# A change to a kernel

A Trainium2 kernel in raw Bass. Each change is traced through the code before it is run; then its result is given, and at the end why.

## The inputs

From the reference program:

~~~python
kernel_name = 'mk_gnn_resnorm_d4_gnn_r8_07f14a'
~~~

The reference program's inputs, by name, type and shape:

~~~text
x: float32 [12500, 64]
src: int32 [200000]
dst: int32 [200000]
edge_weight: float32 [200000]
edge_weight1: float32 [200000, 1]
L0_gnn_W1: float32 [64, 128]
L0_gnn_b1: float32 [128]
L0_gnn_W2: float32 [128, 64]
L0_gnn_b2: float32 [64]
L0_gnn_W3: float32 [64, 128]
L0_gnn_b3: float32 [128]
L0_gnn_W4: float32 [128, 64]
L0_gnn_b4: float32 [64]
L1_gnn_W1: float32 [128, 128]
L1_gnn_b1: float32 [128]
L1_gnn_Wt: float32 [1, 128]
L1_gnn_bt: float32 [128]
L1_gnn_W2: float32 [128, 128]
L1_gnn_b2: float32 [128]
L2_gnn_W1: float32 [64, 64]
L2_gnn_b1: float32 [64]
L2_gnn_W2: float32 [64, 64]
L2_gnn_b2: float32 [64]
L2_gnn_Wl: float32 [64, 64]
L2_gnn_bl: float32 [64]
L3_gnn_W1: float32 [3, 64, 64]
L3_gnn_b1: float32 [3, 64]
L3_gnn_gamma: float32 [3, 64]
L3_gnn_beta: float32 [3, 64]
L3_gnn_W2: float32 [3, 64, 64]
L3_gnn_b2: float32 [3, 64]
~~~

## The kernel

This version passes the check below. Parts that the changes do not touch are left out, as marked.

~~~python
from contextlib import ExitStack
import concourse.bass as bass
from concourse import mybir
ALU = mybir.AluOpType
ACT = mybir.ActivationFunctionType
AX = mybir.AxisListType
F32 = mybir.dt.float32
BF16 = mybir.dt.bfloat16
I32 = mybir.dt.int32
U32 = mybir.dt.uint32
P = 128
N = 12500
E = 200000
F = 64
H = 128
J = -(-N // P)
NPAD = J * P
U = 14
S = 4
T = -(-E // (P * S * U)) * S * U
G = T // U
EPAD = T * P
PAD_NODE = NPAD - 1
C = 7
NC = J // C
U1 = 8
K1 = 4
G1 = T // U1
TURNS = G // S
PARTS = [7, 4, 2, 1]
PART_OF = [q for q, n in enumerate(PARTS) for _ in range(n)]
TURNS1 = G1 // 2
CTURNS = NC // 2
CW = C * P // 2
KIND = ["wide", "narrow", "wide_skip", "residual", "conv", "conv_out", "gin", "gin", "gin"]
PHASES = len(KIND)
LN_AFTER = {3: 1, 5: 3, 8: 4}
ZERO_ROW = EPAD
ZERO_PHASES = (1, 2)
ZW = T * H // (G * len(ZERO_PHASES))
BN_PARTS = 25
BN_LEN = N // BN_PARTS
LN_EPS = 1e-5
BN_EPS = 1e-5
assert U % 2 == 0
assert sum(PARTS) == U
assert BN_PARTS * BN_LEN == N and BN_LEN <= 512
assert NC * C == J and NC % 2 == 0 and G % S == 0 and S % 2 == 0 and G1 % 2 == 0 and G1 * U1 == T and PAD_NODE >= N
assert U1 % K1 == 0 and G == NC * 2 * S and K1 == S
assert ZW * G * len(ZERO_PHASES) == T * H and ZW <= C * H
class Tally:
    def __init__(self, sem):
        self.sem, self.base, self.n = sem, 0, 0
    def up(self, ins, by=1):
        ins.then_inc(self.sem, by)
        self.n += by
        return ins
    def value(self):
        return self.base + self.n
    def enter(self, i, per_turn):
        self.start, self.per_turn = self.base + self.n, per_turn
        self.base, self.n = self.start + i * per_turn, 0
    def leave(self, turns):
        assert self.n == self.per_turn, (self.n, self.per_turn)
        self.base, self.n = self.start + turns * self.per_turn, 0
def gnn_program(nc, x_nodes, src_cols, dst_cols, weight_cols, time_cols, src_row, first_row, before, weights, out):
    with ExitStack() as ctx:
        def sb(name, shape, dt=F32):
            return ctx.enter_context(nc.sbuf_tensor(name, shape, dt))[:]
        def psum(name, shape):
            return ctx.enter_context(nc.psum_tensor(name, shape, F32))[:]
        def sem(name):
            return ctx.enter_context(nc.semaphore(name))
        table = nc.dram_tensor("table", (NPAD, F), F32).ap()
        partial = nc.dram_tensor("partial", (EPAD + P, F), F32).ap()
        table_v = table.rearrange("(p j) f -> p (j f)", p=P)
        partial_v = partial[0:EPAD, :].rearrange("(p t) f -> p (t f)", p=P)
        table_s = nc.dram_tensor("table_s", (NPAD, H), F32).ap()
        table_t = nc.dram_tensor("table_t", (NPAD, H), F32).ap()
        fill_t = nc.dram_tensor("fill_t", (EPAD, H), F32).ap()
        fill_v = fill_t.rearrange("(p t) f -> p (t f)", p=P)
        partial1 = nc.dram_tensor("partial1", (EPAD + P, H), F32).ap()
        partial1_v = partial1[0:EPAD, :].rearrange("(p t) f -> p (t f)", p=P)
        by_src = [nc.dram_tensor("by_src%d" % u, (NPAD, H), F32).ap() for u in range(K1)]
        by_src_v = [a.rearrange("(p j) f -> p (j f)", p=P) for a in by_src]
        in_order = {"src_cols": nc.dram_tensor("sorted_src_cols", (P, T), I32).ap(),
                    "src_row": nc.dram_tensor("sorted_src_row", (T, P), I32).ap(),
                    "time_cols": nc.dram_tensor("sorted_time_cols", (P, T), F32).ap()}
        dst_line = nc.dram_tensor("sorted_dst", (P, T), I32).ap()
        moved = [nc.dram_tensor("moved%d" % d, (EPAD, 4), F32).ap() for d in range(2)]
# ... lines 91 to 94 left out
        own = sb("own", [P, J * F])
        big = sb("big", [P, NPAD])
        edge_w = sb("edge_w", [P, T])
        src_idx_pad = sb("src_idx", [P, T + S * U], U32)
        src_idx = src_idx_pad[:, 0:T]
        mask_pad = sb("mask", [P, T + S * U])
        mask = mask_pad[:, 0:T]
        mask_g = sb("mask_g", [P, S, U])
        mask1_g = sb("mask1_g", [P, 2, U1])
        t_last = sb("t_last", [P, H])
        rows = sb("rows", [P, S, U * F])
        idx = sb("idx", [P, S, U], U32)
        node_idx = sb("node_idx", [P, J + 2 * C], U32)
        node_pos = sb("node_pos", [P, J], U32)
        nidx = sb("nidx", [P, 2, C], U32)
        agg = sb("agg", [P, 2, C * F])
        z = sb("z", [P, 2, C * F])
        tmp = sb("tmp", [P, C * F])
        zT = sb("zT", [F, C * P])
        hT = sb("hT", [P, C * P])
        bent = [hT[0:F, :], zT[:]]
# ... lines 116 to 150 left out
        HOT = U * P
# ... lines 152 to 179 left out
        W = {}
# ... lines 181 to 191 left out
        deg_ready = sem("deg_ready")
        cum_ready = sem("cum_ready")
        root_ready = sem("root_ready")
        root_in = sem("root_in")
        own_ready = sem("own_ready")
        table_out = sem("table_out")
        idx_ready = sem("idx_ready")
        pool_go = sem("pool_go")
        rows_in = [[sem("rows_in%d_%d" % (s, q)) for q in range(len(PARTS))] for s in range(S)]
        summed = sem("summed")
        stored = [sem("stored%d" % s) for s in range(S)]
        carry_turned = sem("carry_turned")
        carry_in = sem("carry_in")
        carry_added = sem("carry_added")
        nidx_ready = sem("nidx_ready")
        agg_in = [sem("agg_in0"), sem("agg_in1")]
        z_ready = sem("z_ready")
        z_turned = sem("z_turned")
        zT_ready = sem("zT_ready")
# ... lines 211 to 246 left out
        MATS = {0: (W["W1"][0], W["b1"][0], W["W2"][0]), 2: (W["W3"][0], W["b3"][0], W["W4"][0])}
# ... lines 248 to 251 left out
        TURNED = sorted(MATS)
        AHEAD = {"wide": 2, "wide_skip": 1, "conv": 2, "conv_out": 2}
        AHEAD_TWO = [k for k in TURNED if AHEAD.get(KIND[k]) == 2]
        HT_EXTRA = {k: NC * max(0, k - 6) for k in TURNED}
        LOADS = [(x_cur[:], x_nodes), (dst_i, dst_cols), (src_i, src_cols), (edge_w, weight_cols), (before_c, before),
                 (first_b, first_row.partition_broadcast(P))]
        for name, (t, ap, kind) in W.items():
            LOADS.append((t[:], ap.partition_broadcast(P) if kind == "row" else ap))
        def if_unsorted(eng):
            eng.wait_ge(flag_ready, 1)
            return eng.If(eng.value_load(sort_flag[0:1, 0:1], min_val=0, max_val=1) > 0)
        @block.sync
        def _(sp):
            for dst, source in LOADS:
                sp.dma_start(dst, source).then_inc(inputs_in, 16)
            for name, source in (("src_cols", src_cols), ("src_row", src_row), ("time_cols", time_cols)):
                sp.dma_start(in_order[name], source).then_inc(copies_in, 16)
            with if_unsorted(sp):
                sp.dma_start(time_i, time_cols).then_inc(cols_in, 16)
                for d in range(2):
                    sp.wait_ge(edge_moved, 16 * T * (d + 1))
                    by_edge = "(t p) q -> p t q" if d == 0 else "(p t) q -> p t q"
                    sp.dma_start(edges, moved[d].rearrange(by_edge, p=P)).then_inc(edges_in, 16)
                sp.wait_ge(unpacked, 1)
# ... lines 276 to 280 left out
                    sp.dma_start(dst_line, dst_i).then_inc(lines_out, 16)
                    sp.wait_ge(lines_out, 64)
                    sp.dma_start(before_c[1:P, :], dst_line[0:P - 1, T - 1:T]).then_inc(again_in, 16)
                    sp.dma_start(first_b, dst_line[:, 0].partition_broadcast(P)).then_inc(again_in, 16)
            sp.wait_ge(zero_made, 1)
            sp.dma_start(partial[EPAD:EPAD + P, :], zeros[:, 0:F]).then_inc(zero_in, 16)
            sp.dma_start(partial1[EPAD:EPAD + P, :], zeros[:, 0:H]).then_inc(zero_in, 16)
            for s in range(S):
                sp.sem_inc(stored[s], 16)
            def store_table(k):
                with sp.Fori(0, NC) as c:
                    sp.wait_ge(own_ready, c + NC * k + 1)
                    sp.dma_start(table_v[:, bass.ds(c * (C * F), C * F)], own[:, bass.ds(c * (C * F), C * F)]).then_inc(table_out, 16)
            def layer1():
                for h in range(2):
                    sp.sem_inc(s_out[h], 16)
                with sp.Fori(0, CTURNS) as i:
                    for h in range(2):
                        c = i * 2 + h
                        at = bass.ds(c * (C * H), C * H)
                        sp.wait_ge(new_s_ready, c + 1)
                        sp.dma_start(table_s.rearrange("(p j) f -> p (j f)", p=P)[:, at], new_s[:, h]).then_inc(s_out[h], 16)
                        sp.wait_ge(new_t_ready, c + 1)
                        sp.dma_start(table_t.rearrange("(p j) f -> p (j f)", p=P)[:, at], new_t[:, h]).then_inc(t_saved[h], 16)
                for h in range(2):
                    sp.wait_ge(s_out[h], 16 * CTURNS + 16)
                    sp.wait_ge(t_saved[h], 16 * CTURNS)
                    sp.wait_ge(t_out[h], 16 * C * CTURNS)
                sp.wait_ge(copies_in, 48)
                for h in range(2):
                    sp.sem_inc(stored1[h], 16)
                def load_group(m, h):
                    at = bass.ds(m * U1, U1)
                    sp.wait_ge(edge_free1, m + 1)
                    sp.dma_start(time_c[:, h, :], in_order["time_cols"][:, at]).then_inc(edge_in[h], 16)
                    sp.dma_start(src_c[:, h, :], in_order["src_cols"][:, at]).then_inc(edge_in[h], 16)
                    sp.dma_start(src_b[:, h, :], in_order["src_row"].rearrange("t p -> (t p)")[bass.ds(m * (U1 * P), U1 * P)]
                                 .partition_broadcast(P)).then_inc(edge_in[h], 16)
                    sp.dma_start(rows_t[:, h], fill_v[:, bass.ds(m * W1G, W1G)]).then_inc(edge_in[h], 16)
                def store_group(m, h):
                    sp.wait_ge(summed1, m + 1)
                    sp.dma_start(partial1_v[:, bass.ds(m * W1G, W1G)], sums1[:, h]).then_inc(stored1[h], 16)
                for h in range(2):
                    load_group(h, h)
                with sp.Fori(0, TURNS1 - 1) as i:
                    for h in range(2):
                        load_group(i * 2 + (h + 2), h)
                        store_group(i * 2 + h, h)
                for h in range(2):
                    store_group(2 * (TURNS1 - 1) + h, h)
                for h in range(2):
                    sp.wait_ge(stored1[h], TURNS1 * 16 + 16)
                for u in range(K1):
                    sp.wait_ge(added[u], 16 * U1 // K1 * G1)
                with sp.Fori(0, CTURNS) as i:
                    for h in range(2):
                        c = i * 2 + h
                        sp.wait_ge(parts_free, c + 1)
                        for u in range(K1):
                            sp.dma_start(both_parts[:, h, u, :], by_src_v[u][:, bass.ds(c * (C * H), C * H)]).then_inc(parts_in[h], 16)
            for k in range(PHASES):
                if k == 4:
                    layer1()
                store_table(k)
                each = 2 * S
                with sp.Fori(0, G // each) as i:
                    for q in range(each):
                        n = i * each + q
                        s = q % S
                        sp.wait_ge(summed, n + (G * k + S + 1))
                        sp.dma_start(partial_v[:, bass.ds(n * (U * F), U * F)], rows[:, s]).then_inc(stored[s], 16)
                        if k in ZERO_PHASES:
                            sp.dma_start(fill_v[:, bass.ds((n + ZERO_PHASES.index(k) * G) * ZW, ZW)],
                                         zeros[:, 0:ZW]).then_inc(fill_zeroed, 16)
                        if k == 3 and q % 2:
                            sp.dma_start(by_src_v[q // 2][:, bass.ds(i * (C * H), C * H)], zeros[:, 0:C * H]).then_inc(zeroed, 16)
            with sp.Fori(0, NC) as c:
                at = bass.ds(c * (C * F), C * F)
                sp.wait_ge(result_ready, c + 1)
                sp.dma_start(out[:, at], x_cur[:, at]).then_inc(result_out, 16)
            sp.wait_ge(result_out, 16 * NC)
            sp.wait_ge(inputs_in, 16 * len(LOADS))
            sp.wait_ge(copies_in, 48)
            sp.wait_ge(zero_in, 32)
            sp.wait_ge(zeroed, 16 * NC * K1)
            sp.wait_ge(fill_zeroed, 16 * G * len(ZERO_PHASES))
            sp.wait_ge(table_out, 16 * NC * PHASES)
            for s in range(S):
                sp.wait_ge(stored[s], 16 * TURNS * PHASES + 16)
        @block.gpsimd
        def _(pool):
# ... lines 372 to 377 left out
                        pool.wait_ge(rank_ready, t + (T * d + 1))
                        pool.sem_inc(pool_go, 1)
                        pool.indirect_dma_start(
                            out=moved[d], out_offset=bass.IndirectOffsetOnAxis(ap=move_idx, axis=0),
                            in_=moving, in_offset=None).then_inc(edge_moved, 16)
                        pool.wait_ge(edge_moved, t * 16 + (16 * T * d + 16))
                        pool.sem_inc(edge_free, 1)
            def gather_edges(k):
                pool.wait_ge(table_out, 16 * NC * (k + 1))
                with pool.Fori(0, TURNS) as i:
                    for s in range(S):
                        n = (i + TURNS * k) * S + s
                        pool.wait_ge(idx_ready, n + 1)
                        pool.wait_ge(stored[s], (i + TURNS * k) * 16 + 16)
                        pool.wait_ge(summed, n + 2)
                        pool.sem_inc(pool_go, 1)
                        for u in range(U):
                            pool.indirect_dma_start(
                                out=rows[:, s, u * F:(u + 1) * F], out_offset=None, in_=table,
                                in_offset=bass.IndirectOffsetOnAxis(ap=idx[:, s, u:u + 1], axis=0),
                            ).then_inc(rows_in[s][PART_OF[u]], 16)
            def add_carries(k):
                for s in range(S):
                    pool.wait_ge(stored[s], 16 * TURNS * (k + 1) + 16)
                pool.wait_ge(zero_in, 32)
                pool.wait_ge(carry_in, k + 1)
                pool.indirect_dma_start(
                    out=partial, out_offset=bass.IndirectOffsetOnAxis(ap=carry_idx, axis=0),
                    in_=carry_rows[:, 0:F], in_offset=None, compute_op=ALU.add,
                ).then_inc(carry_added, 16)
                pool.wait_ge(carry_added, 16 * (k + 1))
            def gather_nodes(k):
                with pool.Fori(0, CTURNS) as i:
                    for h in range(2):
                        pool.wait_ge(nidx_ready, (i + (CTURNS + 1) * k) * 2 + h + 1)
                        pool.sem_inc(pool_go, 1)
                        for c in range(C):
                            pool.indirect_dma_start(
                                out=agg[:, h, c * F:(c + 1) * F], out_offset=None, in_=partial,
                                in_offset=bass.IndirectOffsetOnAxis(ap=nidx[:, h, c:c + 1], axis=0),
                            ).then_inc(agg_in[h], 16)
            def layer1():
                def gather(m, h):
                    pool.wait_ge(idx1_ready, m + 1)
                    pool.sem_inc(pool_go, 1)
                    for u in range(U1):
                        pool.indirect_dma_start(
                            out=rows_s[:, h, u * H:(u + 1) * H], out_offset=None, in_=table_s,
                            in_offset=bass.IndirectOffsetOnAxis(ap=idx1[:, h, u:u + 1], axis=0),
                        ).then_inc(rows1_in[h], 16)
# ... lines 428 to 444 left out
                def place_targets(m, h):
                    pool.wait_ge(pos_ready, m + 1)
                    pool.wait_ge(new_t_ready, m + 1)
                    pool.sem_inc(pool_go, 1)
                    for c in range(C):
                        pool.indirect_dma_start(
                            out=fill_t, out_offset=bass.IndirectOffsetOnAxis(ap=nidx[:, h, c:c + 1], axis=0),
                            in_=new_t[:, h, c * H:(c + 1) * H], in_offset=None,
                            bounds_check=EPAD - 1, oob_is_err=False,
                        ).then_inc(t_out[h], 16)
                pool.wait_ge(fill_zeroed, 16 * G * len(ZERO_PHASES))
                pool.wait_ge(zeroed, 16 * NC * K1)
                pool.sem_inc(t_free, 2)
# ... lines 458 to 510 left out
        def _(pe):
# ... lines 512 to 531 left out
            def clear(counts):
                pe.matmul(counts, zero_lo, zero_hi, start=True, stop=False, skip_group_check=True)
            def close(counts):
                return pe.matmul(counts, zero_lo, zero_hi, start=False, stop=True, skip_group_check=True)
            def count(counts, h):
                for u in range(U):
                    ins = pe.matmul(counts, hot_lo[:, h, u // 2, :, u % 2], hot_hi[:, h, u // 2, :, u % 2], start=False, stop=False, skip_group_check=True)
                return ins
# ... lines 540 to 552 left out
            def count_sources():
                clear(src_counts)
                pe.sem_inc(count_used, 2)
                with pe.Fori(0, G // 2) as i:
                    for h in range(2):
                        pe.wait_ge(count_ready, i * 2 + h + 1)
                        pe.sem_inc(pe_go, 1)
                        count(src_counts, h).then_inc(count_used, 1)
                close(src_counts).then_inc(src_counted, 1)
            def chain_carries(k):
                pe.wait_ge(summed, G * (k + 1) + S)
                pe.matmul(ps_last[:, 0, 0:F], chain, rows[:, S - 1, (U - 1) * F:U * F], start=True, stop=True).then_inc(carry_turned, 1)
            def transform_nodes(k):
                first, _, second = MATS[k]
                wide = first.shape[1]
                gin = KIND[k] == "gin"
                done = NC * TURNED.index(k)
                def turn(c, h):
                    pe.wait_ge(z_ready, c + (done + 1))
                    pe.sem_inc(pe_go, 1)
                    for b in range(C):
                        ins = pe.transpose(ps_main[0:F, b // 4, (b % 4) * P:(b % 4 + 1) * P],
                                           z[:, h, b * F:(b + 1) * F], ident[:])
                    ins.then_inc(z_turned, 1)
                def widen(c):
                    pe.wait_ge(zT_ready, c + (done + 1))
                    pe.sem_inc(pe_go, 1)
                    for b in range(2):
                        ins = pe.matmul(ps_main[0:wide, 2 + b, 0:CW], first, zT[:, b * CW:(b + 1) * CW],
                                        start=True, stop=True)
                    ins.then_inc(h_done, 1)
                def project(c, h):
                    if KIND[k] == "wide_skip":
                        pe.wait_ge(skip_ready, c + 1)
                    else:
                        pe.wait_ge(hT_ready, c + (done + HT_EXTRA[k] + 1))
                    pe.sem_inc(pe_go, 1)
                    for b in range(C):
                        ins = pe.matmul(ps_out[:, h, b * F:(b + 1) * F], hT[0:wide, b * P:(b + 1) * P], second,
                                        start=True, stop=True)
                    ins.then_inc(o_done, 1)
# ... lines 594 to 654 left out
                def merge_hidden(m, h):
                    pe.wait_ge(hid_ready, m + 1)
                    pe.wait_ge(same_ready, m + 1)
                    pe.sem_inc(pe_go, 1)
                    for u in range(U1):
                        ins = pe.matmul(ps_main[:, 2 * h + u // 4, (u % 4) * H:(u % 4 + 1) * H], same[:, h, u],
                                        hid[:, h, u * H:(u + 1) * H], start=True, stop=True)
                    ins.then_inc(group1_done, 1)
# ... lines 663 to 697 left out
                    transform_nodes(k)
                if k == 3:
                    layer1()
        @block.scalar
        def _(act):
            with if_unsorted(act):
                act.sem_inc(act_go, 1)
            act.wait_ge(root_ready, 1)
            nc.scalar.activation(dinv[:], small[:, 0], ACT.Sqrt).then_inc(root_in, 1)
            def take_carries(k):
                act.wait_ge(carry_turned, k + 1)
                nc.scalar.copy(carry_rows[:, 0:F], ps_last[:, 0, 0:F]).then_inc(carry_in, 1)
            def bend_nodes(k):
                first, bias, _ = MATS[k]
                wide = first.shape[1]
                kind = KIND[k]
                bend = ACT.Identity if kind in ("conv_out", "gin") else ACT.Relu
                done = NC * TURNED.index(k)
                def take_turned(c):
                    act.wait_ge(z_turned, c + (done + 1))
                    act.sem_inc(act_go, 1)
                    nc.scalar.copy(zT[:, 0:512], ps_main[0:F, 0])
                    nc.scalar.copy(zT[:, 512:C * P], ps_main[0:F, 1, 0:C * P - 512]).then_inc(zT_ready, 1)
                def bend_block(c):
                    act.wait_ge(h_done, c + (done + 1))
                    act.sem_inc(act_go, 1)
                    if kind != "gin":
                        for b in range(2):
                            ins = nc.scalar.activation(hT[0:wide, b * CW:(b + 1) * CW],
                                                       ps_main[0:wide, 2 + b, 0:CW], bend, bias=bias)
                    if kind in ("gin", "wide"):
                        for b in range(2):
                            ins = nc.scalar.activation(big[0:wide, bass.ds(c * (C * P) + b * CW, CW)],
                                                       ps_main[0:wide, 2 + b, 0:CW], bend, bias=bias)
                    ins.then_inc(hT_ready, 1)
                if kind == "gin":
                    with act.Fori(0, NC) as c:
                        take_turned(c)
                        bend_block(c)
                else:
                    take_turned(0)
                    with act.Fori(0, NC - 1) as c:
                        bend_block(c)
                        take_turned(c + 1)
                    bend_block(NC - 1)
                if kind == "gin":
                    act.wait_ge(bn_var, k - 5)
                    nc.scalar.activation(bn[:, 3:4], bn[:, 2:3], ACT.Sqrt).then_inc(bn_root, 1)
                    act.wait_ge(bn_ready, k - 5)
                    with act.Fori(0, CTURNS) as i:
                        for h in range(2):
                            c = i * 2 + h
                            act.wait_ge(o_done, c + (NC * TURNED.index(k) - 1))
                            act.sem_inc(act_go, 1)
                            nc.scalar.activation(bent[h], big[0:F, bass.ds(c * (C * P), C * P)], ACT.Relu,
                                                 bias=bn[:, 5:6], scale=bn[:, 4:5]).then_inc(hT_ready, 1)
            def root(n):
                act.wait_ge(ln_var, n)
                nc.scalar.activation(small[:, 3], small[:, 2], ACT.Sqrt).then_inc(ln_root, 1)
            def layer1():
                def turn_features(m):
                    act.wait_ge(x_turned, m + 1)
                    act.sem_inc(act_go, 1)
                    nc.scalar.copy(zT[:, 0:512], ps_out[0:F, 0])
                    nc.scalar.copy(zT[:, 512:C * P], ps_out[0:F, 1, 0:C * P - 512]).then_inc(xT_ready, 1)
                def take_targets(m, h):
                    act.wait_ge(st_done, m + 1)
                    act.wait_ge(t_free, m + 1)
                    act.sem_inc(act_go, 1)
                    nc.scalar.copy(new_t[:, h, 0:512], ps_main[:, 2])
                    nc.scalar.copy(new_t[:, h, 512:C * H], ps_main[:, 3, 0:C * H - 512]).then_inc(new_t_ready, 1)
                with act.Fori(0, CTURNS) as i:
                    for h in range(2):
                        turn_features(i * 2 + h)
                        take_targets(i * 2 + h, h)
                def bend_hidden(m, h):
                    act.wait_ge(time_ready, m + 1)
                    act.sem_inc(act_go, 1)
                    nc.scalar.activation(t_emb, t_emb, ACT.Silu).then_inc(t_ready, 1)
                    act.wait_ge(arg_ready, m + 1)
                    act.wait_ge(group1_done, m + 1)
                    act.sem_inc(act_go, 1)
                    nc.scalar.activation(hid[:, h], arg, ACT.Silu).then_inc(hid_ready, 1)
                def take_merged(m, h):
                    act.wait_ge(group1_done, m + 3)
                    act.wait_ge(added_free, m + 1)
                    act.sem_inc(act_go, 1)
                    nc.scalar.copy(merged[:, h, 0:512], ps_main[:, 2 * h])
                    nc.scalar.copy(merged[:, h, 512:1024], ps_main[:, 2 * h + 1]).then_inc(merged_out, 1)
                last = G1 - 1
                bend_hidden(0, 0)
                with act.Fori(0, TURNS1 - 1) as i:
                    for h in range(2):
                        bend_hidden(i * 2 + (h + 1), 1 - h)
                        take_merged(i * 2 + h, h)
                bend_hidden(last, 1)
                take_merged(last - 1, 0)
                take_merged(last, 1)
                act.wait_ge(carry1_turned, 1)
                nc.scalar.copy(carry_rows, ps_last[:, 0, 0:H]).then_inc(carry1_in, 1)
                for u in range(K1):
                    act.wait_ge(added[u], 16 * U1 // K1 * G1)
                act.sem_inc(parts_free, 2)
                with act.Fori(0, NC) as c:
                    act.wait_ge(sd_turned, c + 2)
                    for b, (start, end) in enumerate(((0, 512), (512, C * P))):
                        nc.scalar.copy(hT[:, start:end], ps_main[:, b, 0:end - start])
                        ins = nc.scalar.copy(dT[:, start:end], ps_main[:, 2 + b, 0:end - start])
                    ins.then_inc(sd_ready, 1)
            for k in range(PHASES):
                take_carries(k)
                if k in MATS:
                    bend_nodes(k)
                if k in LN_AFTER:
                    root(LN_AFTER[k])
                if k == 3:
                    layer1()
                    root(2)
        @block.vector
        def _(v):
            tt, ts = nc.vector.tensor_tensor, nc.vector.tensor_scalar
            step = v_step
            def settle():
                v.wait_ge(step.sem, step.value())
            def per_node(t, j0, n=C):
                return t[:, bass.ds(j0, n)].unsqueeze(2).to_broadcast([P, n, F])
            def split(t):
                return t.rearrange("p (j f) -> p j f", f=F)
            def sort_edges():
                def then(ins):
                    s_step.up(ins)
                    v.wait_ge(s_step.sem, s_step.value())
                def tile_hot(t):
                    v.wait_ge(digit_used, s_used[0])
                    v.sem_inc(v_go, 1)
                    then(nc.vector.tensor_copy(digit_col, digit[:, bass.ds(t, 1)]))
                    ts(digit_hot, iota_f, digit_col, None, ALU.is_equal).then_inc(digit_ready, 1)
                v.wait_ge(cols_in, 16)
                for q, source in enumerate((src_i, dst_i, edge_w, time_i)):
                    then(nc.vector.tensor_copy(edges[:, :, q], source))
                for d in range(2):
# ... lines 839 to 888 left out
            step.up(ts(upper[:], iota_f[:], part_f[:], None, ALU.is_gt))
            v.wait_ge(inputs_in, 16 * len(LOADS))
            step.up(tt(col_f[:, 1:T], dst_i[:, 1:T], dst_i[:, 0:T - 1], ALU.is_lt))
            step.up(tt(col_f[:, 0:1], dst_i[:, 0:1], before_c, ALU.is_lt))
# ... lines 893 to 898 left out
            def parts(source, lo, hi):
                step.up(ts(col_i, source, P - 1, None, ALU.bitwise_and))
                settle()
                step.up(nc.vector.tensor_copy(lo, col_i))
                settle()
                step.up(ts(col_i, source, 7, None, ALU.logical_shift_right))
                settle()
                step.up(nc.vector.tensor_copy(hi, col_i))
                settle()
            parts(dst_i, dst_lo, dst_hi)
            v.sem_inc(keys_ready, 1)
            def hot(target, key, at, width):
                shape = [P, target.shape[1], width, 2]
                return tt(target, iota_pair[:, 0:width].unsqueeze(1).to_broadcast(shape),
                          key[:, at].rearrange("p (v w) -> p v w", w=2).unsqueeze(2).to_broadcast(shape), ALU.is_equal)
# ... lines 914 to 935 left out
            for s in range(S):
                step.up(nc.vector.tensor_copy(mask_g[:, s], mask[:, s * U:(s + 1) * U]))
                nc.vector.tensor_copy(idx[:, s], src_idx[:, s * U:(s + 1) * U]).then_inc(idx_ready, 1)
            v.sem_inc(summed, S)
            v.wait_ge(counted, 1)
# ... lines 941 to 970 left out
            def make_table(kind, chunk, c):
                if kind == "scaled":
                    tt(split(own[:, chunk]), split(x_cur[:, chunk]), per_node(dinv, c * C), ALU.mult).then_inc(own_ready, 1)
                else:
                    nc.vector.tensor_copy(own[:, chunk], x_cur[:, chunk]).then_inc(own_ready, 1)
            CENTER_STEPS = 5
            def center(c):
                def on():
                    settle()
                    v.sem_inc(v_go, 1)
# ... lines 981 to 983 left out
                on()
                step.up(ts(small[:, 1][:, nodes], small[:, 0][:, nodes], 1.0 / F, None, ALU.mult))
                on()
                step.up(tt(split(own[:, at]), split(x_cur[:, at]), per_node(small[:, 1], c * C), ALU.subtract))
                on()
                step.up(tt(tmp[:], own[:, at], own[:, at], ALU.mult))
                on()
                step.up(nc.vector.tensor_reduce(small[:, 0][:, nodes], split(tmp[:]), AX.X, ALU.add))
            def add_runs(k, weighted):
                if k > 0:
                    v.wait_ge(carry_turned, k)
                step.up(nc.vector.memset(rows[:, S - 1, (U - 1) * F:U * F], 0.0))
                settle()
                with v.Fori(0, TURNS) as i:
                    step.enter(i, S * (U + 1 + weighted * len(PARTS)))
                    for s in range(S):
                        n = (i + TURNS * k) * S + s
                        if k == 0:
                            v.wait_ge(count_used, n + 1)
                            v.sem_inc(v_go, 1)
                        for u in range(U):
                            q = PART_OF[u]
                            if u == 0 or PART_OF[u - 1] != q:
                                n_in = PARTS[q]
                                v.wait_ge(rows_in[s][q], (i + TURNS * k) * (16 * n_in) + 16 * n_in)
                                v.sem_inc(v_go, 1)
                                if weighted:
                                    fresh = rows[:, s, u * F:(u + n_in) * F].rearrange("p (u f) -> p u f", f=F)
                                    weight = edge_w[:, bass.ds((i * S + s) * U + u, n_in)].unsqueeze(2).to_broadcast([P, n_in, F])
                                    step.up(tt(fresh, fresh, weight, ALU.mult))
                            before = rows[:, s, (u - 1) * F:u * F] if u else rows[:, (s - 1) % S, (U - 1) * F:U * F]
                            settle()
                            v.sem_inc(v_go, 1)
                            step.up(nc.vector.scalar_tensor_tensor(
                                rows[:, s, u * F:(u + 1) * F], before, mask_g[:, s, u:u + 1],
                                rows[:, s, u * F:(u + 1) * F], ALU.mult, ALU.add))
                            if k == 0:
                                pair, at = slice(u // 2, u // 2 + 1), bass.ds(n * U + u // 2 * 2, 2)
                                if u % 2 == 0:
                                    hot(hot_lo[:, s % 2, pair], src_lo, at, P)
                                else:
                                    ins = hot(hot_hi[:, s % 2, pair], src_hi, at, J)
                                    if u == U - 1:
                                        ins.then_inc(count_ready, 1)
                        settle()
                        v.sem_inc(summed, 1)
                        ahead = bass.ds((i * S + (s + S)) * U, U)
                        nc.vector.tensor_copy(idx[:, s], src_idx_pad[:, ahead]).then_inc(idx_ready, 1)
                        step.up(nc.vector.tensor_copy(mask_g[:, s], mask_pad[:, ahead]))
                    step.leave(TURNS)
                settle()
            def finish_nodes(k):
                kind = KIND[k]
                per = {"wide": 1, "wide_skip": 1, "narrow": 3, "residual": 5 + CENTER_STEPS, "conv": 1, "conv_out": 3 + CENTER_STEPS, "gin": 0}[kind]
                for h in range(2):
                    nc.vector.tensor_copy(nidx[:, h], node_idx[:, h * C:(h + 1) * C]).then_inc(nidx_ready, 1)
                done = NC * TURNED.index(k) if k in MATS else 0
                def take_sums(c, h, turn, free=False, first=False):
                    chunk = bass.ds(c * (C * F), C * F)
                    v.wait_ge(agg_in[h], (turn + CTURNS * k) * (16 * C) + 16 * C)
                    v.sem_inc(v_go, 1)
                    if not free:
                        v.wait_ge(z_turned, c + (done - 1))
                        v.sem_inc(v_go, 1)
                    if kind == "gin":
                        tt(z[:, h], agg[:, h], own[:, chunk], ALU.add).then_inc(z_ready, 1)
                    else:
                        if kind in AHEAD:
                            settle()
# ... lines 1053 to 1057 left out
                        v.sem_inc(v_go, 1)
                        ins = tt(split(z[:, h]), split(tmp[:]), per_node(dinv, c * C), ALU.mult)
                        if k in MATS:
                            ins.then_inc(z_ready, 1)
                        else:
                            step.up(ins)
                    nc.vector.tensor_copy(nidx[:, h], node_idx[:, bass.ds(c * C + 2 * C, C)]).then_inc(nidx_ready, 1)
                def finish(c, h, last_taken=None):
                    chunk = bass.ds(c * (C * F), C * F)
                    if kind in ("narrow", "residual"):
# ... lines 1068 to 1073 left out
                        if kind == "narrow":
                            nc.vector.scalar_tensor_tensor(split(own[:, chunk]), split(tmp[:]), 0.0,
                                                           per_node(dinv, c * C), ALU.max, ALU.mult).then_inc(own_ready, 1)
                        else:
                            step.up(nc.vector.scalar_tensor_tensor(z[:, h], tmp[:], 0.0, x_cur[:, chunk],
# ... lines 1079 to 1100 left out
                    else:
                        tt(split(own[:, chunk]), split(product), per_node(dinv, c * C), ALU.mult).then_inc(own_ready, 1)
                if kind in AHEAD:
                    ahead = AHEAD[kind]
# ... lines 1105 to 1134 left out
            def norm_hidden(k):
# ... lines 1136 to 1153 left out
                with v.Fori(0, CTURNS) as i:
                    step.enter(i, 2 * (1 + CENTER_STEPS) if last else 0)
                    for h in range(2):
# ... lines 1157 to 1164 left out
                        tt(split(z[:, h]), split(ps_out[:, h, 0:C * F]), W["gb2"][0][:, l * F:(l + 1) * F].unsqueeze(1)
                           .to_broadcast([P, C, F]), ALU.add).then_inc(o_taken, 1)
                        v.wait_ge(o_taken, c + (NC * l + 3))
                        v.sem_inc(v_go, 1)
# ... lines 1169 to 1174 left out
                    step.leave(CTURNS)
            def norm_layer(table, last=False):
                settle()
                ts(small[:, 2], small[:, 0], 1.0 / F, LN_EPS, ALU.mult, ALU.add).then_inc(ln_var, 1)
                norm_layer.n += 1
                v.wait_ge(ln_root, norm_layer.n)
# ... lines 1181 to 1197 left out
            def layer1():
                def spread(t, n=C):
                    return t.unsqueeze(1).to_broadcast([P, n, t.shape[1]])
                def settled():
                    settle()
                    v.sem_inc(v_go, 1)
                for h in range(2):
                    nc.vector.tensor_copy(z[:, h], x_cur[:, h * (C * F):(h + 1) * (C * F)]).then_inc(x_ready, 1)
                def take_sources(c, h, turn, more):
                    v.wait_ge(t_free, c + 1)
                    v.sem_inc(v_go, 1)
                    nc.vector.tensor_copy(nidx[:, h], node_pos[:, bass.ds(c * C, C)]).then_inc(pos_ready, 1)
                    v.wait_ge(st_done, c + 1)
                    v.wait_ge(s_out[h], turn * 16 + 16)
                    v.sem_inc(v_go, 1)
                    for b, n in ((0, 4), (1, C - 4)):
# ... lines 1214 to 1235 left out
                def place_group(m, h):
                    nc.vector.tensor_copy(idx1[:, h], src_idx_pad[:, bass.ds(m * U1, U1)]).then_inc(idx1_ready, 1)
                    v.sem_inc(edge_free1, 1)
                def by_tile(t):
                    return t.rearrange("p (u c) -> p u c", u=U1)
# ... lines 1241 to 1249 left out
                with v.Fori(0, TURNS1) as i:
                    step.enter(i, 2 * (5 + 2 * U1))
                    for h in range(2):
                        m = i * 2 + h
                        def chain_tiles(target, fresh, last):
                            for u in range(U1):
                                before = target[:, h, (u - 1) * H:u * H] if u else last
                                settled()
                                step.up(nc.vector.scalar_tensor_tensor(
                                    target[:, h, u * H:(u + 1) * H], before, mask1_g[:, h, u:u + 1],
                                    fresh[:, h, u * H:(u + 1) * H], ALU.mult, ALU.add))
# ... lines 1261 to 1302 left out
                        nc.vector.scalar_tensor_tensor(add_idx[:, h], earlier[:, h], float(2 * NPAD),
                                                       src_idx[:, bass.ds(m * U1, U1)], ALU.mult, ALU.add).then_inc(add_idx_ready, 1)
                        v.wait_ge(hid_ready, m + 1)
                        v.wait_ge(stored1[h], i * 16 + 16)
# ... lines 1307 to 1312 left out
                for h in range(2):
                    nc.vector.tensor_copy(nidx[:, h], node_idx[:, h * C:(h + 1) * C]).then_inc(nidx1_ready, 1)
                def sum_parts(c, h, turn, begun=True):
                    v.wait_ge(parts_in[h], turn * (16 * K1) + 16 * K1)
                    if begun:
                        v.wait_ge(sd_turned, c)
                    v.sem_inc(v_go, 1)
                    step.up(tt(part_sums[:, h], both_parts[:, h, 0:2], both_parts[:, h, 2:4], ALU.add))
                    settled()
                    v.sem_inc(parts_free, 1)
                    tt(part_sums[:, h, 0], part_sums[:, h, 0], part_sums[:, h, 1], ALU.add).then_inc(parts_summed, 1)
                def add_updates(c, h):
                    chunk = bass.ds(c * (C * F), C * F)
                    v.wait_ge(sd_turned, c + 2)
                    v.sem_inc(v_go, 1)
                    nc.vector.tensor_copy(nidx[:, h], node_idx[:, bass.ds(c * C + 2 * C, C)]).then_inc(nidx1_ready, 1)
                    v.wait_ge(o1_done, c + 1)
                    settled()
                    tt(x_cur[:, chunk], ps_out[:, h, 0:C * F], x_cur[:, chunk], ALU.add).then_inc(o1_taken, 1)
                    v.wait_ge(o1_taken, c + 3)
                    center(c)
# ... lines 1334 to 1363 left out
BY_HIDDEN = ("L3_gnn_b1", "L3_gnn_gamma", "L3_gnn_beta")
def kernel(x, src, dst, edge_weight, edge_weight1, **w):
# ... lines 1366 to 1368 left out
    def padded(a, n, value):
        a = np.asarray(a).reshape(len(a), -1)
        return np.concatenate([a, np.full((n - len(a), a.shape[1]), value, a.dtype)])
# ... lines 1372 to 1390 left out
    ap = {n: nc.dram_tensor("in_" + n, a.shape, mybir.dt.from_np(a.dtype), kind="ExternalInput").ap() for n, a in arrays.items()}
    def mat(name):
        return (ap[name], list(ap[name].shape), "mat")
    def row(name):
        return (ap[name], [P, ap[name].shape[0]], "row")
    def col(name):
        return (ap[name].rearrange("(p o) -> p o", o=1), [ap[name].shape[0], 1], "col")
# ... lines 1398 to 1404 left out
    def layers_in(name):
        return (ap[name].rearrange("l k m -> k l m"), [F, 3, F], "mat")
    def layer_cols(name):
        return (ap[name], [F, 3], "mat")
# ... lines 1409 to 1411 left out
    out = nc.dram_tensor("out_0_dram", (P, J * F), F32, kind="ExternalOutput").ap()
# ... lines 1413 to 1418 left out
~~~

## The check

Each version is built for the chip and then run in the instruction-level simulator with its race detector on. The run must end, and the outputs must be finite and agree with the reference within bounds. A version can fail by a data race, a semaphore race, a deadlock, NaN or inf, wrong values, a read of memory that it has not written, or a refusal by the build. The simulator fills memory that was never written with NaN and refuses most reads of bytes that still belong to an earlier tile.

## Change 1, to the kernel above

~~~diff
--- before.py
+++ after.py
@@ -29,6 +29,10 @@
 TURNS = G // S
 PARTS = [7, 4, 2, 1]
 PART_OF = [q for q, n in enumerate(PARTS) for _ in range(n)]
+PAIRS = TURNS // 2
+FETCH_SEMS = 8
+PER_SEM = P // FETCH_SEMS
+SP_ROWS = [11, 11, 11, 11, 11, 9, 0, 0]
 TURNS1 = G1 // 2
 CTURNS = NC // 2
 CW = C * P // 2
@@ -43,7 +47,7 @@
 LN_EPS = 1e-5
 BN_EPS = 1e-5
 assert U % 2 == 0
-assert sum(PARTS) == U
+assert sum(PARTS) == U and PARTS[-1] == 1 and TURNS % 2 == 0 and sum(SP_ROWS) == P // 2 and len(SP_ROWS) == 2 * S
 assert BN_PARTS * BN_LEN == N and BN_LEN <= 512
 assert NC * C == J and NC % 2 == 0 and G % S == 0 and S % 2 == 0 and G1 % 2 == 0 and G1 * U1 == T and PAD_NODE >= N
 assert U1 % K1 == 0 and G == NC * 2 * S and K1 == S
@@ -103,6 +107,7 @@
         mask1_g = sb("mask1_g", [P, 2, U1])
         t_last = sb("t_last", [P, H])
         rows = sb("rows", [P, S, U * F])
+        fetched = sb("fetched", [P, PAIRS * F])
         idx = sb("idx", [P, S, U], U32)
         node_idx = sb("node_idx", [P, J + 2 * C], U32)
         node_pos = sb("node_pos", [P, J], U32)
@@ -198,6 +203,7 @@
         idx_ready = sem("idx_ready")
         pool_go = sem("pool_go")
         rows_in = [[sem("rows_in%d_%d" % (s, q)) for q in range(len(PARTS))] for s in range(S)]
+        fetch_in = [sem("fetch_in%d" % q) for q in range(FETCH_SEMS)]
         summed = sem("summed")
         stored = [sem("stored%d" % s) for s in range(S)]
         carry_turned = sem("carry_turned")
@@ -260,6 +266,10 @@
         def if_unsorted(eng):
             eng.wait_ge(flag_ready, 1)
             return eng.If(eng.value_load(sort_flag[0:1, 0:1], min_val=0, max_val=1) > 0)
+        def fetch_row(eng, i, p):
+            column = (i * (2 * S) + (2 * S - 1)) * U + (U - 1)
+            row = eng.value_load(src_idx_pad[p:p + 1, bass.ds(column, 1)], min_val=0, max_val=NPAD - 1)
+            eng.dma_start(fetched[p:p + 1, bass.ds(i * F, F)], table[bass.ds(row, 1), :]).then_inc(fetch_in[p // PER_SEM], 16)
         @block.sync
         def _(sp):
             for dst, source in LOADS:
@@ -343,10 +353,14 @@
                     layer1()
                 store_table(k)
                 each = 2 * S
+                sp.wait_ge(table_out, 16 * NC * (k + 1))
+                sp.wait_ge(idx_ready, S)
                 with sp.Fori(0, G // each) as i:
                     for q in range(each):
                         n = i * each + q
                         s = q % S
+                        for p in range(sum(SP_ROWS[:q]), sum(SP_ROWS[:q + 1])):
+                            fetch_row(sp, i, p)
                         sp.wait_ge(summed, n + (G * k + S + 1))
                         sp.dma_start(partial_v[:, bass.ds(n * (U * F), U * F)], rows[:, s]).then_inc(stored[s], 16)
                         if k in ZERO_PHASES:
@@ -384,14 +398,15 @@
                         pool.sem_inc(edge_free, 1)
             def gather_edges(k):
                 pool.wait_ge(table_out, 16 * NC * (k + 1))
-                with pool.Fori(0, TURNS) as i:
-                    for s in range(S):
-                        n = (i + TURNS * k) * S + s
+                with pool.Fori(0, PAIRS) as i:
+                    for q in range(2 * S):
+                        s, turn = q % S, i * 2 + (q // S + TURNS * k)
+                        n = i * (2 * S) + (q + TURNS * S * k)
                         pool.wait_ge(idx_ready, n + 1)
-                        pool.wait_ge(stored[s], (i + TURNS * k) * 16 + 16)
+                        pool.wait_ge(stored[s], turn * 16 + 16)
                         pool.wait_ge(summed, n + 2)
                         pool.sem_inc(pool_go, 1)
-                        for u in range(U):
+                        for u in range(U - 1 if q == 2 * S - 1 else U):
                             pool.indirect_dma_start(
                                 out=rows[:, s, u * F:(u + 1) * F], out_offset=None, in_=table,
                                 in_offset=bass.IndirectOffsetOnAxis(ap=idx[:, s, u:u + 1], axis=0),
@@ -704,6 +719,12 @@
                 act.sem_inc(act_go, 1)
             act.wait_ge(root_ready, 1)
             nc.scalar.activation(dinv[:], small[:, 0], ACT.Sqrt).then_inc(root_in, 1)
+            def fetch_rows(k):
+                act.wait_ge(table_out, 16 * NC * (k + 1))
+                act.wait_ge(idx_ready, S)
+                with act.Fori(0, PAIRS) as i:
+                    for p in range(P // 2, P):
+                        fetch_row(act, i, p)
             def take_carries(k):
                 act.wait_ge(carry_turned, k + 1)
                 nc.scalar.copy(carry_rows[:, 0:F], ps_last[:, 0, 0:F]).then_inc(carry_in, 1)
@@ -805,6 +826,7 @@
                         ins = nc.scalar.copy(dT[:, start:end], ps_main[:, 2 + b, 0:end - start])
                     ins.then_inc(sd_ready, 1)
             for k in range(PHASES):
+                fetch_rows(k)
                 take_carries(k)
                 if k in MATS:
                     bend_nodes(k)
@@ -994,10 +1016,12 @@
                     v.wait_ge(carry_turned, k)
                 step.up(nc.vector.memset(rows[:, S - 1, (U - 1) * F:U * F], 0.0))
                 settle()
-                with v.Fori(0, TURNS) as i:
-                    step.enter(i, S * (U + 1 + weighted * len(PARTS)))
-                    for s in range(S):
-                        n = (i + TURNS * k) * S + s
+                with v.Fori(0, PAIRS) as i:
+                    step.enter(i, 2 * S * (U + 1 + weighted * len(PARTS)))
+                    for slot in range(2 * S):
+                        s, turn = slot % S, i * 2 + (slot // S + TURNS * k)
+                        here = i * (2 * S) + slot
+                        n = here + TURNS * S * k
                         if k == 0:
                             v.wait_ge(count_used, n + 1)
                             v.sem_inc(v_go, 1)
@@ -1005,18 +1029,27 @@
                             q = PART_OF[u]
                             if u == 0 or PART_OF[u - 1] != q:
                                 n_in = PARTS[q]
-                                v.wait_ge(rows_in[s][q], (i + TURNS * k) * (16 * n_in) + 16 * n_in)
+                                by_row = slot == 2 * S - 1 and q == len(PARTS) - 1
+                                if by_row:
+                                    for part in range(FETCH_SEMS):
+                                        v.wait_ge(fetch_in[part], (i + PAIRS * k) * (16 * PER_SEM) + 16 * PER_SEM)
+                                elif s == S - 1 and q == len(PARTS) - 1:
+                                    v.wait_ge(rows_in[s][q], (i + PAIRS * k) * 16 + 16)
+                                else:
+                                    v.wait_ge(rows_in[s][q], turn * (16 * n_in) + 16 * n_in)
                                 v.sem_inc(v_go, 1)
                                 if weighted:
-                                    fresh = rows[:, s, u * F:(u + n_in) * F].rearrange("p (u f) -> p u f", f=F)
-                                    weight = edge_w[:, bass.ds((i * S + s) * U + u, n_in)].unsqueeze(2).to_broadcast([P, n_in, F])
+                                    fresh = fetched[:, bass.ds(i * F, F)] if by_row else rows[:, s, u * F:(u + n_in) * F]
+                                    fresh = fresh.rearrange("p (u f) -> p u f", f=F)
+                                    weight = edge_w[:, bass.ds(here * U + u, n_in)].unsqueeze(2).to_broadcast([P, n_in, F])
                                     step.up(tt(fresh, fresh, weight, ALU.mult))
                             before = rows[:, s, (u - 1) * F:u * F] if u else rows[:, (s - 1) % S, (U - 1) * F:U * F]
                             settle()
                             v.sem_inc(v_go, 1)
+                            taken = fetched[:, bass.ds(i * F, F)] if by_row else rows[:, s, u * F:(u + 1) * F]
                             step.up(nc.vector.scalar_tensor_tensor(
                                 rows[:, s, u * F:(u + 1) * F], before, mask_g[:, s, u:u + 1],
-                                rows[:, s, u * F:(u + 1) * F], ALU.mult, ALU.add))
+                                taken, ALU.mult, ALU.add))
                             if k == 0:
                                 pair, at = slice(u // 2, u // 2 + 1), bass.ds(n * U + u // 2 * 2, 2)
                                 if u % 2 == 0:
@@ -1027,10 +1060,10 @@
                                         ins.then_inc(count_ready, 1)
                         settle()
                         v.sem_inc(summed, 1)
-                        ahead = bass.ds((i * S + (s + S)) * U, U)
+                        ahead = bass.ds((i * (2 * S) + (slot + S)) * U, U)
                         nc.vector.tensor_copy(idx[:, s], src_idx_pad[:, ahead]).then_inc(idx_ready, 1)
                         step.up(nc.vector.tensor_copy(mask_g[:, s], mask_pad[:, ahead]))
-                    step.leave(TURNS)
+                    step.leave(PAIRS)
                 settle()
             def finish_nodes(k):
                 kind = KIND[k]
~~~

### Trace

1. Hunks in order.
- Constants: PAIRS, FETCH_SEMS, PER_SEM and SP_ROWS, with an extended assert.
- SBUF: `fetched` [P, PAIRS * F].
- Semaphores: eight `fetch_in`.
- `fetch_row`: a register load from `src_idx_pad`, then a one-row DMA `table` -> `fetched`.
- SP: waits on `table_out` and `idx_ready`, and row fetches among the stores.
- Pool: the gather loop goes by pairs of turns and drops one gather in slot 7.
- ACT: `fetch_rows(k)` for partitions 64..127, ahead of `take_carries(k)`.
- DVE: `add_runs` goes by pairs, waits on `fetch_in`, and reads `fetched` for the last tile of slot 7.

2. Constants. T = 28*56 = 1568, G = 112, TURNS = 28, PAIRS = 14, PER_SEM = 16. SP_ROWS = 5*11 + 9 = 64 = P // 2, with length 8 = 2 * S. PARTS ends in 1. Every assert holds. `fetched` takes 14*64*4 = 3584 bytes per partition. Many allocations are left out, so neither the space total nor the semaphore total can be formed.

3. Which edge column is fetched? `column = (i * (2 * S) + (2 * S - 1)) * U + (U - 1)` gives 111 at i=0, 783 at i=6 and 1567 at i=13. The last is T-1, inside the array. The dropped gather is u=13 of slot 7, that is of group 8i+7, and the same column. Indices match.

4. Is `src_idx_pad` written before the two queues load from it? Both wait `idx_ready, S`. Those four increments come from DVE copies that read `src_idx`, so its preparation lies behind them; the preparing lines are left out. `table` is behind `table_out, 16 * NC * (k + 1)`. Phase k+1 stores cannot start before ACT passes that wait, because `carry_in` of phase k comes later on ACT. The operands are DRAM and SBUF, issued from SP and ACT, which is legal for plain DMA.

5. Pool, by hand. For i=0, q=7, k=0: s=3, turn=1, n=7, and it waits `stored[3]` >= 32. In the old code turn 1 gave 16+16, the same. For i=13, q=7, k=8: turn = 26+1+224 = 251, n = 104+7+896 = 1007, the last one. Part 3 of slot 3 is now gathered once per pair, and DVE waits `(i + PAIRS * k) * 16 + 16`: 16 at i=0, 32 at i=1. Parts 0..2 still get one set per turn and use `turn`. Counts agree.

6. May DVE overwrite `rows[:, 3, 13*F:]` in slot 7 while the slot 3 store still reads it? There is no gather into it now. DVE has already waited for `rows_in[3][0]` of this turn, and those gathers were issued only after Pool's `stored[3] >= turn * 16 + 16`. That wait closes it. Slot 4 takes `before` from slot 3's tile 13, which nothing overwrites until slot 7, and the next pair's slot 0 reads the tile slot 7 wrote.

7. `step` accounting. Each slot makes 14 chain steps, one mask step, and four weighted steps where weighted. `step.enter` gives 2 * S times that, and `step.leave(PAIRS)` matches. `ahead` at slot 7 of i=13 is (104+11)*14 = 1610, ending at 1624 = T + S*U, inside the pad. `here * U + u` is the phase-local column, as before. `taken` is only `fetched` with `by_row` set in the same u pass, since part 3 has a single tile.

8. SP order. For i=0, q=0..5 issue 11,11,11,11,11,9 fetches, then each q waits `summed` and stores. Can this block? DVE needs the fetches only in slot 7, and every one is issued by q=5, whose own wait needs slot 5 only. No cycle. For i=1 the first SP fetch follows q=7's wait, `summed >= 7 + G*k + 5`, which DVE raises after slot 7 of pair 0. DVE had by then waited all `fetch_in`. So for semaphores 0..3 (partitions 0..63), only sixteen DMAs of one pair are ever in flight, and 256 is exactly their total. Sound.

9. ACT order. The body is
`with act.Fori(0, PAIRS) as i: for p in range(P // 2, P): fetch_row(act, i, p)`.
The waits on `table_out` and `idx_ready` stand before the loop and nothing waits inside it. ACT issues 64 DMAs for i=0, then 64 for i=1, and so on to i=13. `value_load` waits for an index, not for an earlier DMA. So `fetch_in[4]` (partitions 64..79) may have 14*16 = 224 DMAs in flight, each adding 16.

10. Do DVE's waits on those semaphores identify their DMAs? At pair 0, k=0 it waits `fetch_in[4] >= 256`, meant as sixteen DMAs with i=0. Fifteen complete i=0 DMAs give 240, and one completed i=1 DMA gives 256. The wait passes with one partition of `fetched[:, 0:64]` not landed. Partial counts do the same, as the Trainium skill's DMA page says of two DMAs in flight that share one semaphore: increments of the later fill the count. It also says completion is not FIFO per issuing engine, so ACT's issue order does not help. At i=6 the threshold is 1792, still open to increments from i=7..13. At i=13 it is 3584, all of the phase, and exact.

11. Does another wait order pair 1's ACT fetches after DVE's pair 0 wait? ACT waits for neither `summed` nor any `fetch_in`. DVE's other waits in slot 7 concern Pool gathers, its own steps and, in phase 0, PE's `count_used`. Separate columns per pair in `fetched` protect the bytes from overwriting, but not the count. Nothing closes it, so different increments can meet the wait.

12. Consequence for data: the chain read or weight multiply of `fetched[:, bass.ds(i * F, F)]` may precede the DMA's write. The root is the shared count; an unordered read is its result, and a read of unwritten memory in phase 0 would need an actual late arrival.

13. Remaining places. Reuse of `fetched` in phase k+1: its fetches are behind `table_out` of k+1, which is behind DVE's use. Largest `fetch_in` value: 14*9*256 = 32256, below the 50176 that `edge_moved` can reach. ACT in phase 4 reaches `fetch_rows` after layer1's work, with stores of phase 4 not depending on later ACT work. Register use of 64 loads per body is unknown builder behaviour and carries no verdict.

14. Weighing: indices, counts, slot reuse and progress hold up. The fault is ACT's unpaced loop on `fetch_in[4..7]`, met at the first pair of phase 0: a semaphore race is expected ahead of a data race. The chief doubt is whether the detector takes one queue's completions as ordered.

Verdict before the run: it fails with a semaphore race (chance of passing: 27 in 100).

### Result

The version failed with a semaphore race.

~~~text
SemaphoreRace: DVE (I-40016) waits for semaphore $140 fetch_in4 >= 256, which can be met by Activation (I-22489) (incremented it to 16), Activation (I-22515) (incremented it to 32), Activation (I-22541) (incremented it to 48), Activation (I-22567) (incremented it to 64), Activation (I-22593) (incremented it to 80), Activation (I-22619) (incremented it to 96), Activation (I-22645) (incremented it to 112), Activation (I-22671) (incremented it to 128), Activation (I-22697) (incremented it to 144), Activation (I-22723) (incremented it to 160), Activation (I-22749) (incremented it to 176), Activation (I-22775) (incremented it to 192), Activation (I-22801) (incremented it to 208), Activation (I-22827) (incremented it to 224), Activation (I-22853) (incremented it to 240), Activation (I-22879) (incremented it to 256) and also by Activation (I-22489) (incremented it to 272), Activation (I-22515) 
~~~

## Trying a fix

Steps 9 and 10 found this: DVE's `fetch_in4 >= 256` can be met by Activation's sixteen increments up to 256, or also by I-22489 and I-22515 (272 onward, message cut). Pair i's ACT fetches must follow all increments of earlier pairs on `fetch_in[4..7]`.

~~~diff
--- before.py
+++ after.py
@@ -724,4 +724,7 @@
                 act.wait_ge(idx_ready, S)
                 with act.Fori(0, PAIRS) as i:
+                    for part in range(FETCH_SEMS // 2, FETCH_SEMS):
+                        act.wait_ge(fetch_in[part], (i + PAIRS * k) * (16 * PER_SEM))
+                    act.sem_inc(act_go, 1)
                     for p in range(P // 2, P):
                         fetch_row(act, i, p)
~~~

Each new wait demands every increment of earlier pairs, and the next pair's DMAs are issued only after it, so they are ordered after the increments that DVE's wait counts. At i=0 of phase 0 the threshold is 0; at i=1 it is 256. ACT waits only for DMAs already issued, so no cycle arises. SP's half is paced by `summed`. The remaining risk is a fault hidden later, such as a race on left-out index preparation. Chance of passing: 85 in 100.

The patched version passed the check.

The pass confirms that ordering ACT's pairs closes the race, and that step 8's pacing of SP holds; the patched version was not run on a chip. The try says that ACT's fetches must follow the earlier increments. Ordering them after DVE's wait, as `summed` does for SP, would also be safe. ACT may no longer issue a pair's fetches while those of an earlier pair are in flight, but it may still run ahead of DVE. All four semaphores must hold the earlier pairs' full count before partition 64 is fetched, though partitions 64 to 79 use only `fetch_in[4]`. A wait before each group of sixteen would be enough by the same rule. Whether `act.sem_inc(act_go, 1)` is needed was not tested alone.

## Why change 1 failed

The deciding rule comes from the Trainium skill's DMA page: DMAs in flight on one semaphore complete in no fixed order, even from one issuing engine, so a count short of their total does not say which of them landed.

Before the change this tile came by Pool's gather on `rows_in[3][3]`, and Pool's waits on `stored[3]` and `summed` held back the next turn's gather.

A chip would be exposed too: that page reports stale data on trn2 when two DMAs in flight share a semaphore. This kernel there: not run.

The trace in hindsight. Steps 9 to 11 decided it and hold. The result settles the doubt in step 14 for this wait: the detector does not take one queue's increments of the shared semaphore as ordered. Step 12's early read stays likely, since the message names only the semaphore. Step 2's space and semaphore totals and step 4's preparation of `src_idx` rested on left-out lines; the build went through, so both totals fitted, and the patched version passed with that preparation unchanged.

To carry over. When DMAs move to another queue inside a loop, check each wait on the semaphore that the trips share. Where that wait counts less than the total of all the trips, the next trip's DMAs must be ordered after that wait, as SP's are through `summed`, or after the increments that it counts, as ACT's are in the patch. Separate destination columns per trip protect the bytes, not the count.
